# Finer context transposes and paced DMA issue on the sync queue

A Trainium2 kernel in raw Bass, reviewed for correctness before it was run.

## The reference

~~~python
import numpy as np
import jax
import jax.numpy as jnp
def _softmax(x, axis=-1):
    return jax.nn.softmax(x, axis=axis)
def _gelu(x):
    return jax.nn.gelu(x, approximate=True)
def _silu(x):
    return jax.nn.silu(x)
def _sigmoid(x):
    return jax.nn.sigmoid(x)
def _layernorm(x, axis=-1, eps=1e-05):
    m = jnp.mean(x, axis=axis, keepdims=True)
    v = jnp.var(x, axis=axis, keepdims=True)
    return (x - m) / jnp.sqrt(v + eps)
def _scatter_add(tgt, idx, src, axis=0):
    return tgt.at[idx].add(src)
def _segment_sum(src, seg, n):
    return jax.ops.segment_sum(src, seg, n)
kernel_name = 'mk_perceiver_d1_seqx_r2_420c5b'
def setup_inputs(seed: int=0):
    np.random.seed(seed)
    _w = jnp.asarray
    def _rec_inputs():
        import jax
        import jax.numpy as jnp
        _rk = jax.random.key(seed)
        x = -9.806e-05 + 1 * jax.random.normal(jax.random.fold_in(_rk, 1), (8, 64, 512), jnp.float32)
        _lenS = 64 - jax.random.randint(jax.random.fold_in(_rk, 7), (8,), 0, max(1, 64 // 4) + 1, jnp.int32)
        _lenS2 = 1601 - jax.random.randint(jax.random.fold_in(_rk, 8), (8,), 0, max(1, 1601 // 4) + 1, jnp.int32)
        _ctx_1024P = jax.random.normal(jax.random.fold_in(_rk, 11), (8, 16, 512), jnp.float32)
        _ctx_1024c = jax.random.dirichlet(jax.random.fold_in(_rk, 511), 0.3 * jnp.ones((16,), jnp.float32), (8, 1601))
        _ctx_1024t = jnp.einsum('bsk,bkd->bsd', _ctx_1024c, _ctx_1024P)
        _ctx_1024t = _ctx_1024t * jax.lax.rsqrt(jnp.mean(jnp.square(_ctx_1024t)) + 1e-12) * 0.953939
        ctx_1024 = -1.52775e-05 + 0.999936 * (_ctx_1024t + 0.3 * jax.random.normal(jax.random.fold_in(_rk, 611), (8, 1601, 512), jnp.float32))
        return (x, ctx_1024)
    x, ctx_1024 = _rec_inputs()
    def _L0_xattn_setup():
        import jax, jax.numpy as jnp
        import numpy as np
        D = 512
        NUM_ITERS = 3
        EPS = 1e-06
        SCALE = D ** (-0.5)
        def rmsnorm(x, w, eps=EPS):
            return x * jax.lax.rsqrt(jnp.mean(x * x, axis=-1, keepdims=True) + eps) * w
        def gru_cell(x, h, wih, whh, bih, bhh):
            gx = x @ wih.T + bih
            gh = h @ whh.T + bhh
            xr, xz, xn = jnp.split(gx, 3, axis=-1)
            hr, hz, hn = jnp.split(gh, 3, axis=-1)
            r = jax.nn.sigmoid(xr + hr)
            z = jax.nn.sigmoid(xz + hz)
            n = jnp.tanh(xn + r * hn)
            return (1.0 - z) * n + z * h
        key = jax.random.key(seed)
        ks = jax.random.split(key, 8)
        B, K, M, d = (8, 64, 2048, D)
        w_std = d ** (-0.5)
        return {'slots': jax.random.normal(ks[0], (B, K, d), jnp.float32), 'P': jax.random.normal(ks[1], (B, M, d), jnp.float32), 'Wq': jax.random.normal(ks[2], (d, d), jnp.float32) * w_std, 'Wk': jax.random.normal(ks[3], (d, d), jnp.float32) * w_std, 'Wv': jax.random.normal(ks[4], (d, d), jnp.float32) * w_std, 'gru_wih': jax.random.normal(ks[5], (3 * d, d), jnp.float32) * w_std, 'gru_whh': jax.random.normal(ks[6], (3 * d, d), jnp.float32) * w_std, 'gru_bih': jnp.zeros((3 * d,), jnp.float32), 'gru_bhh': jnp.zeros((3 * d,), jnp.float32), 'slot_norm_w': jnp.ones((d,), jnp.float32), 'input_norm_w': jnp.ones((d,), jnp.float32)}
    _L0_xattn_all = _L0_xattn_setup()
    _L0_xattn_in = {k: v for k, v in _L0_xattn_all.items() if k in ('Wq', 'Wk', 'Wv', 'gru_wih', 'gru_whh', 'gru_bih', 'gru_bhh', 'slot_norm_w', 'input_norm_w')}
    del _L0_xattn_all
    def _L0_attn_setup():
        import math
        import jax, jax.numpy as jnp
        import numpy as np
        HEADS = 16
        key = jax.random.key(seed)
        k1, k2, k3, k4, k5 = jax.random.split(key, 5)
        B, S, D = (2, 1024, 512)
        return {'x': jax.random.normal(k1, (B, S, D), dtype=jnp.float32), 'Wqkv': jax.random.normal(k2, (3 * D, D), dtype=jnp.float32) * (1.0 / math.sqrt(D)), 'bqkv': jax.random.normal(k3, (3 * D,), dtype=jnp.float32) * 0.02, 'Wo': jax.random.normal(k4, (D, D), dtype=jnp.float32) * (1.0 / math.sqrt(D)), 'bo': jax.random.normal(k5, (D,), dtype=jnp.float32) * 0.02}
    _L0_attn_all = _L0_attn_setup()
    _L0_attn_in = {k: v for k, v in _L0_attn_all.items() if k in ('Wqkv', 'bqkv', 'Wo', 'bo')}
    del _L0_attn_all
    def _L0_ffn_setup():
        import jax, jax.numpy as jnp
        import numpy as np
        BEST_K = 2
        def _expert(xf, w1, w3, w2):
            return jax.nn.silu(xf @ w1) * (xf @ w3) @ w2
        key = jax.random.key(seed)
        ks = jax.random.split(key, 9)
        E, S_sh, D, H = (8, 2, 512, 256)
        B, S = (2, 1024)
        w = lambda k, shape: jax.random.normal(k, shape, dtype=jnp.float32) * 0.02
        return {'x': jax.random.normal(ks[0], (B, S, D), dtype=jnp.float32), 'router_w': w(ks[1], (D, E)), 'router_b': jnp.zeros((E,), dtype=jnp.float32), 'routed_w1': w(ks[2], (E, D, H)), 'routed_w3': w(ks[3], (E, D, H)), 'routed_w2': w(ks[4], (E, H, D)), 'shared_w1': w(ks[5], (S_sh, D, H)), 'shared_w3': w(ks[6], (S_sh, D, H)), 'shared_w2': w(ks[7], (S_sh, H, D))}
    _L0_ffn_all = _L0_ffn_setup()
    _L0_ffn_in = {k: v for k, v in _L0_ffn_all.items() if k in ('router_w', 'router_b', 'routed_w1', 'routed_w3', 'routed_w2', 'shared_w1', 'shared_w3', 'shared_w2')}
    del _L0_ffn_all
    return {'x': x, 'ctx_1024': ctx_1024, 'L0_xattn_Wq': _L0_xattn_in['Wq'], 'L0_xattn_Wk': _L0_xattn_in['Wk'], 'L0_xattn_Wv': _L0_xattn_in['Wv'], 'L0_xattn_gru_wih': _L0_xattn_in['gru_wih'], 'L0_xattn_gru_whh': _L0_xattn_in['gru_whh'], 'L0_xattn_gru_bih': _L0_xattn_in['gru_bih'], 'L0_xattn_gru_bhh': _L0_xattn_in['gru_bhh'], 'L0_xattn_slot_norm_w': _L0_xattn_in['slot_norm_w'], 'L0_xattn_input_norm_w': _L0_xattn_in['input_norm_w'], 'L0_attn_Wqkv': _L0_attn_in['Wqkv'], 'L0_attn_bqkv': _L0_attn_in['bqkv'], 'L0_attn_Wo': _L0_attn_in['Wo'], 'L0_attn_bo': _L0_attn_in['bo'], 'L0_ffn_router_w': _L0_ffn_in['router_w'], 'L0_ffn_router_b': _L0_ffn_in['router_b'], 'L0_ffn_routed_w1': _L0_ffn_in['routed_w1'], 'L0_ffn_routed_w3': _L0_ffn_in['routed_w3'], 'L0_ffn_routed_w2': _L0_ffn_in['routed_w2'], 'L0_ffn_shared_w1': _L0_ffn_in['shared_w1'], 'L0_ffn_shared_w3': _L0_ffn_in['shared_w3'], 'L0_ffn_shared_w2': _L0_ffn_in['shared_w2']}
def reference(x, ctx_1024, L0_xattn_Wq, L0_xattn_Wk, L0_xattn_Wv, L0_xattn_gru_wih, L0_xattn_gru_whh, L0_xattn_gru_bih, L0_xattn_gru_bhh, L0_xattn_slot_norm_w, L0_xattn_input_norm_w, L0_attn_Wqkv, L0_attn_bqkv, L0_attn_Wo, L0_attn_bo, L0_ffn_router_w, L0_ffn_router_b, L0_ffn_routed_w1, L0_ffn_routed_w3, L0_ffn_routed_w2, L0_ffn_shared_w1, L0_ffn_shared_w3, L0_ffn_shared_w2):
    import jax
    import jax.numpy as jnp
    def _L0_xattn_ref(slots, P, Wq, Wk, Wv, gru_wih, gru_whh, gru_bih, gru_bhh, slot_norm_w, input_norm_w):
        import jax, jax.numpy as jnp
        import numpy as np
        D = 512
        NUM_ITERS = 3
        EPS = 1e-06
        SCALE = D ** (-0.5)
        def rmsnorm(x, w, eps=EPS):
            return x * jax.lax.rsqrt(jnp.mean(x * x, axis=-1, keepdims=True) + eps) * w
        def gru_cell(x, h, wih, whh, bih, bhh):
            gx = x @ wih.T + bih
            gh = h @ whh.T + bhh
            xr, xz, xn = jnp.split(gx, 3, axis=-1)
            hr, hz, hn = jnp.split(gh, 3, axis=-1)
            r = jax.nn.sigmoid(xr + hr)
            z = jax.nn.sigmoid(xz + hz)
            n = jnp.tanh(xn + r * hn)
            return (1.0 - z) * n + z * h
        Pn = rmsnorm(P, input_norm_w)
        k_proj = Pn @ Wk.T
        v_proj = Pn @ Wv.T
        for _ in range(NUM_ITERS):
            sn = rmsnorm(slots, slot_norm_w)
            q_proj = sn @ Wq.T
            scores = jnp.einsum('bkd,bmd->bkm', q_proj, k_proj) * SCALE
            attn = jax.nn.softmax(scores, axis=-2)
            attn = attn / (jnp.sum(attn, axis=-1, keepdims=True) + EPS)
            updates = jnp.einsum('bkm,bmd->bkd', attn, v_proj)
            slots = gru_cell(updates, slots, gru_wih, gru_whh, gru_bih, gru_bhh)
        return slots
    def _L0_attn_ref(x, Wqkv, bqkv, Wo, bo):
        import math
        import jax, jax.numpy as jnp
        import numpy as np
        HEADS = 16
        B, S, D = x.shape
        H = HEADS
        hd = D // H
        qkv = x @ Wqkv.T + bqkv
        qkv = qkv.reshape(B, H, S, 3 * hd)
        q, k, v = jnp.split(qkv, 3, axis=-1)
        scores = jnp.einsum('bhsd,bhtd->bhst', q, k) * (1.0 / math.sqrt(hd))
        attn = jax.nn.softmax(scores, axis=-1)
        vals = jnp.einsum('bhst,bhtd->bhsd', attn, v)
        vals = vals.reshape(B, S, D)
        return vals @ Wo.T + bo
    def _L0_ffn_ref(x, router_w, router_b, routed_w1, routed_w3, routed_w2, shared_w1, shared_w3, shared_w2):
        import jax, jax.numpy as jnp
        import numpy as np
        BEST_K = 2
        def _expert(xf, w1, w3, w2):
            return jax.nn.silu(xf @ w1) * (xf @ w3) @ w2
        B, S, D = x.shape
        T = B * S
        xf = x.reshape(T, D)
        logits = xf @ router_w + router_b
        topk_vals, topk_idx = jax.lax.top_k(logits, BEST_K)
        sparse = jnp.full_like(logits, -jnp.inf)
        sparse = sparse.at[jnp.arange(T)[:, None], topk_idx].set(topk_vals)
        gates = jax.nn.softmax(sparse, axis=-1)
        routed = jax.vmap(_expert, in_axes=(None, 0, 0, 0))(xf, routed_w1, routed_w3, routed_w2)
        routed_out = jnp.einsum('etd,te->td', routed, gates)
        shared_out = jax.vmap(_expert, in_axes=(None, 0, 0, 0))(xf, shared_w1, shared_w3, shared_w2).sum(axis=0)
        return (routed_out + shared_out).reshape(B, S, D)
    x = x + _L0_xattn_ref(_layernorm(x, axis=-1), ctx_1024, L0_xattn_Wq, L0_xattn_Wk, L0_xattn_Wv, L0_xattn_gru_wih, L0_xattn_gru_whh, L0_xattn_gru_bih, L0_xattn_gru_bhh, L0_xattn_slot_norm_w, L0_xattn_input_norm_w)
    x = x + _L0_attn_ref(_layernorm(x, axis=-1), L0_attn_Wqkv, L0_attn_bqkv, L0_attn_Wo, L0_attn_bo)
    x = x + _L0_ffn_ref(_layernorm(x, axis=-1), L0_ffn_router_w, L0_ffn_router_b, L0_ffn_routed_w1, L0_ffn_routed_w3, L0_ffn_routed_w2, L0_ffn_shared_w1, L0_ffn_shared_w3, L0_ffn_shared_w2)
    return x
_drawn_inputs = setup_inputs
def setup_inputs(seed=0):
    import zlib
    import numpy as np
    out = dict(_drawn_inputs(seed))
    spreads = {'L0_xattn_gru_bih': (0.0, 0.1),
     'L0_xattn_gru_bhh': (0.0, 0.1),
     'L0_xattn_slot_norm_w': (1.0, 0.6),
     'L0_xattn_input_norm_w': (1.0, 0.2),
     'L0_ffn_router_b': (0.0, 0.8)}
    factors = {'L0_attn_bqkv': 5.486,
     'L0_attn_bo': 3.748,
     'L0_ffn_router_w': 3.407,
     'L0_ffn_routed_w1': 3.013,
     'L0_ffn_routed_w3': 2.958,
     'L0_ffn_routed_w2': 2.958}
    for name, (base, spread) in spreads.items():
        noise = np.random.default_rng([zlib.crc32(name.encode()), seed]).standard_normal(out[name].shape)
        drawn = base * np.exp(spread * noise) if base else spread * noise
        out[name] = jnp.asarray(drawn.astype(out[name].dtype))
    for name, factor in factors.items():
        out[name] = (out[name] * factor).astype(out[name].dtype)
    return out
~~~

## The kernel before

This version passed the check below.

Parts that the change does not touch are left out, as marked.

~~~python
from contextlib import ExitStack
import concourse.bass as bass
from concourse import mybir
F32 = mybir.dt.float32
F16 = mybir.dt.float16
BF16 = mybir.dt.bfloat16
I32 = mybir.dt.int32
ALU = mybir.AluOpType
ACT = mybir.ActivationFunctionType
AX = mybir.AxisListType.X
P = 128
B, K, D, M = 8, 64, 512, 1601
DC = D // P
MT = -(-M // P)
TAIL = M - (MT - 1) * P
HALVES = 2 * MT
TURNS = ((0, 9), (9, 17), (17, HALVES))
ITERS = 3
PAIRS = B // 2
G3 = 3 * D
GC = G3 // P
ROWS = B * K
RT = ROWS // P
WS = 128.0
AS = 32768.0
SLOT_SCALE = float(D) ** -0.5
RMS_EPS = 1e-6
LN_EPS = 1e-5
HC = 16
HD = D // HC
HG = HC // 4
NJ = 3 * HG
GB = 8
HEAD_SCALE = float(HD) ** -0.5
NE, NS = 8, 2
HH = 2
GS = 4.0
MAGIC = 1597463007.0
CHUNKS = DC + HH
EARLY = 5
IN_PROJECT = 12
IN_HEADS = 28
ROOM = 10 * GB * 64 + DC * D
NB = (2 * ROWS) // P + NE - 1
class Steps:
    def __init__(self, eng, sem):
        self.eng, self.sem, self.base, self.n = eng, sem, 0, 0
    def __call__(self, ins):
        self.n += 1
        ins.then_inc(self.sem, 1)
        return self.n
    def after(self, n):
        self.eng.wait_ge(self.sem, self.base + n)
def rsqrt(dve, st, v, y, t):
    st.after(st(dve.tensor_scalar(y.bitcast(I32), v.bitcast(I32), -0.5, MAGIC, ALU.mult, ALU.add)))
    for _ in range(3):
        st.after(st(dve.tensor_tensor(t, y, y, ALU.mult)))
        st.after(st(dve.scalar_tensor_tensor(t, t, -0.5, v, ALU.mult, ALU.mult)))
        st.after(st(dve.scalar_tensor_tensor(y, t, 1.5, y, ALU.add, ALU.mult)))
def root_seed(dve, st, v, y, ready):
    dve.tensor_scalar(y.bitcast(I32), v.bitcast(I32), -0.5, MAGIC, ALU.mult, ALU.add).then_inc(ready, 1)
def rsqrt_on(pool, st, v, y, t, u, ready):
    st.after(st(pool.tensor_tensor(t, y, y, ALU.mult)))
    st.after(st(pool.tensor_tensor(t, t, v, ALU.mult)))
    st.after(st(pool.tensor_scalar(u, t, 0.375, -1.25, ALU.mult, ALU.add)))
    st.after(st(pool.tensor_tensor(t, t, u, ALU.mult)))
    st.after(st(pool.tensor_scalar(t, t, 1.875, None, ALU.add)))
    st.after(st(pool.tensor_tensor(y, y, t, ALU.mult)))
    st.after(st(pool.tensor_tensor(t, y, y, ALU.mult)))
    st.after(st(pool.tensor_tensor(t, t, v, ALU.mult)))
    st.after(st(pool.tensor_scalar(t, t, -0.5, 1.5, ALU.mult, ALU.add)))
    pool.tensor_tensor(y, y, t, ALU.mult).then_inc(ready, 1)
def layernorm(dve, st, src, dst, stats, mv, small, ready):
    for t in range(RT):
        n = st(dve.bn_stats(stats[:, t], src[:, t]))
    st.after(n)
    for t in range(RT):
        n = st(dve.bn_aggr(mv[:, t], stats[:, t]))
    st.after(n)
# ... lines 80 to 93 left out
def lo_at(t):
    return HALVES - 1 if t == MT - 1 else 2 * t + 2
def whh_hi_at(g):
    return max(2 * g - 1, 0)
# ... lines 98 to 101 left out
def recurrence(nc, c, dram, slots, rows, big, e):
    cleared = []
    with ExitStack() as ctx:
        def sb(name, shape, dt=F32):
            return ctx.enter_context(nc.sbuf_tensor(name, shape, dt))
        def sem(name):
            cleared.append(nc.alloc_semaphore(name=name))
# ... lines 109 to 111 left out
        def part(first, halves):
            return e.wall[:, first:first + halves].rearrange("p s d -> p (s d)")
        unit = [e.wall[:, u * HALVES:(u + 1) * HALVES] for u in range(2)] + [big.last]
        Bt = part(52, 24).rearrange("p (i c g) -> p i c g", i=2, c=DC)
        A = part(76, 8).rearrange("p (i c d) -> p i c d", i=2, c=DC)
# ... lines 117 to 127 left out
        h0_d = nc.dram_tensor("h0_scratch", [P, RT, DC, 2, K], F32)
        res_d = nc.dram_tensor("res_scratch", [P, RT, DC, 2, K], F32)
# ... lines 130 to 180 left out
        def result(b):
            return slots[:, b // 2, :, b % 2 * K:b % 2 * K + K] if b >= 6 else diff[b % 2]
        wqk_in, wv_in, small_in, bias_in, x_in, whh_in = (sem(n) for n in ("wqk_in", "wv_in", "small_in", "bias_in", "x_in", "whh_in"))
        wih_in = [sem(f"wih_in{g}") for g in range(3)]
        consts_done, picks, zeroed = sem("consts_done"), sem("picks"), sem("zeroed")
        vecs_turned, vecs_out, bias_out = sem("vecs_turned"), sem("vecs_out"), sem("bias_out")
        qkv_hi, qkv_split = sem("qkv_hi"), sem("qkv_split")
        turned, turned_hi, turned_lo = sem("turned"), sem("turned_hi"), sem("turned_lo")
        folded, folded_f32, folded_hi, folded_lo = (sem(n) for n in ("folded", "folded_f32", "folded_hi", "folded_lo"))
        whh_hi, whh_lo = sem("whh_hi"), sem("whh_lo")
        whh_turned = [sem(f"whh_turned{g}") for g in range(2)]
        xn_ready, xT_done, h0_ready = (sem(n) for n in ("xn_ready", "xT_done", "h0_ready"))
        h0_stored = sem("h0_stored")
        late_in = sem("late_in")
        vec_in = sem("vec_in")
        ctx_in = [sem(f"ctx_in{u}") for u in range(3)]
        tail_in, squares, normed, tile_high, tile_low = (sem(n) for n in (
            "tail_in", "squares", "normed", "tile_high", "tile_low"))
        tile_turned = [[sem(f"tile_turned{g}_{n}") for g in range(len(TURNS))] for n in range(2)]
        next_in = sem("next_in")
        stored = sems("stored")
        h_first, h_hi, h_sq, h_lo = sems("h_first"), sems("h_hi"), sems("h_sq"), sems("h_lo")
        sq_summed, q_done, q_split = sems("sq_summed"), sems("q_done"), sems("q_split")
        chunks_summed = sems("chunks_summed")
        seeded, rooted, rows_seeded = sems("seeded"), sems("rooted"), sem("rows_seeded")
        scored, shifted, expd = sems("scored"), sems("shifted"), sems("expd")
        attn_f32, attn_hi, attn_lo, attn_summed = sems("attn_f32"), sems("attn_hi"), sems("attn_lo"), sems("attn_summed")
        total_done = sems("total_done")
        updated, u_split, gated = sems("updated"), sems("u_split"), sems("gated")
        rz_tanh, cand_sum, cand_tanh, h_new = sems("rz_tanh"), sems("cand_sum"), sems("cand_tanh"), sems("h_new")
        dve_done, pool_done = sem("s_dve_done"), sem("s_pool_done")
        NF = DC + DC * 3
        DONE = RT - 1
        slot_bank, w_bank, x_bank_of = (0, 1, 4), (5, 4, 0, 1), (0, 1, 2)
        rows_n = slots.rearrange("p t c r -> p t (c r)")
        wqkv_in_rows = wqkv_rows(big)
        def wT_half(j, i):
            return big.wT[:, i, :, j * P:(j + 1) * P]
        ROUNDS = ITERS * PAIRS + 1
        def fold_dst(f, part):
            if f < DC:
                return A[:, part, f, :]
            g, dc = divmod(f - DC, DC)
            return Bt[:, part, dc, g * D:(g + 1) * D]
        def whh_raw(g):
            return whh_halves[:, 2 * g + 2:2 * g + 4].rearrange("p s d -> p (s d)").bitcast(F32)
        def squares_in(r, place):
            k, m = divmod(r, 3)
            spans = ({"w0": (0, 4), "w4": (4, 8), "w5": (8, 11), "w2": (11, MT)}, {"w5": (0, 3), "w2": (3, 9), "w3": (9, MT)}, {})[m]
            b = 2 * k + 1 + m
            return (b, *spans.get(place, (0, 0))) if 1 < b < B else (b, 0, 0)
        def tiles_in(r, place):
            k, m = divmod(r, 3)
            spans = ({"w2": (0, 2), "w3": (2, 4), "w7": (4, 8)}, {"w1": (8, 10), "w1b": (10, MT)},
                     {"w1": (0, 2), "w1b": (2, 5), "w4": (5, 7), "w2": (7, 11), "w3": (11, MT)})[m]
            b = 2 * k + (1, 1, 2)[m]
            return (b, *spans.get(place, (0, 0))) if 1 < b < B else (b, 0, 0)
        def norms_in(r, place):
            k, m = divmod(r, 3)
            b = {(1, "w7"): 2 * k + 2, (0, "w4"): 2 * k + 1}.get((m, place), B)
            return b if 1 < b < B else None
        block = ctx.enter_context(nc.Block())
        @block.sync
        def _(sp):
            def load_context(b, groups=(0, 1, 2)):
                n_rows = dram.ctx[b]
                for j in groups:
                    dst = unit[b % 3][:, 8 * j + 2:8 * j + 10].rearrange("p s d -> p (s d)").bitcast(F32)
                    sp.dma_start(dst, n_rows[4 * P * j:4 * P * (j + 1), :].rearrange("(p t) d -> p (t d)", t=4))\
                        .then_inc(ctx_in[b % 3], 16)
            def load_tail(b):
                sp.dma_start(tail[0:TAIL, :], dram.ctx[b][(MT - 1) * P:M, :]).then_inc(tail_in, 16)
            def turn_context(b):
                n = b % 2
                if b >= 2:
                    sp.wait_ge(scored[n], ITERS * (b // 2))
                for g, (first, end) in enumerate(TURNS):
                    highs, lows = before_half(end)
                    sp.wait_ge(tile_high, b * MT + highs)
                    sp.wait_ge(tile_low, b * MT + lows)
                    sp.dma_start_transpose(ctxT[n][:, DC * first:DC * end], unit[b % 3][:, first:end].rearrange("p s d -> p (s d)"))\
                        .then_inc(tile_turned[n][g], 16)
            sp.dma_start(wqkv_raw[0], dram.Wq.rearrange("(c p) d -> p c d", p=P)).then_inc(wqk_in, 16)
            sp.dma_start(wqkv_raw[1], dram.Wk.rearrange("(c p) d -> p c d", p=P)).then_inc(wqk_in, 16)
            sp.dma_start(w_in_row, dram.input_norm_w.partition_broadcast(P)).then_inc(small_in, 16)
            sp.dma_start(xr, dram.x.rearrange("b k d -> (b k) d").rearrange("(t p) d -> p t d", p=P)).then_inc(x_in, 16)
            sp.dma_start(wqkv_raw[2], dram.Wv.rearrange("(c p) d -> p c d", p=P)).then_inc(wv_in, 16)
            def load_wih(g):
                sp.dma_start(wih_raw[:, DC * g:DC * (g + 1)], dram.gru_wih[g * D:(g + 1) * D, :]
                             .rearrange("(c p) d -> p c d", p=P)).then_inc(wih_in[g], 16)
            load_wih(0)
            sp.wait_ge(zeroed, 2)
            load_context(0)
            load_tail(0)
            load_wih(1)
            load_wih(2)
            sp.dma_start(whh_halves[:, 2:2 * GC + 2].rearrange("p s d -> p (s d)").bitcast(F32).rearrange("p (c d) -> p c d", c=GC),
                         dram.gru_whh.rearrange("(c p) d -> p c d", p=P)).then_inc(whh_in, 16)
            sp.wait_ge(qkv_split, 2 * DC + 1)
            load_context(1, (0, 1))
            sp.wait_ge(turned, GC)
            turn_context(0)
            sp.wait_ge(tile_low, MT)
            load_tail(1)
            for g, (first, end, highs, lows) in enumerate(((0, 16, 9, 7), (16, 2 * GC, GC, GC))):
                if g == 0:
                    sp.wait_ge(h0_stored, 16)
                    sp.wait_ge(h_lo[1], 1)
                sp.wait_ge(whh_hi, highs)
                sp.wait_ge(whh_lo, lows)
                sp.dma_start_transpose(whhT[:, first:end].rearrange("p a c m -> p (a c) m"),
                                       whh_halves[:, first:end].rearrange("p s d -> p (s d)")).then_inc(whh_turned[g], 16)
            sp.wait_ge(folded, NF)
            load_context(2)
            for g in range(2):
                sp.wait_ge(whh_turned[g], 16)
            turn_context(1)
            sp.wait_ge(tile_low, 2 * MT)
            load_tail(2)
            for b in range(2, B):
                turn_context(b)
                if b + 1 < B:
                    sp.wait_ge(updated[b % 2], ITERS * (b // 2))
                    load_context(b + 1)
                    sp.wait_ge(tile_low, (b + 1) * MT)
                    load_tail(b + 1)
            sp.wait_ge(updated[1], ITERS * (PAIRS - 1))
            sp.dma_start(rows, dram.x.rearrange("b k d -> (b k) d").rearrange("(t p) d -> p t d", p=P)).then_inc(big.x_in, 16)
            for n in range(2):
                sp.wait_ge(stored[n], 16 * (PAIRS - 1))
            sp.dma_start(slots[:, 0:RT - 1].rearrange("p t c r -> p (t c r)"),
                         res_d[:, 0:RT - 1].rearrange("p t c n k -> p (t c n k)")).then_inc(big.res_in, 16)
            sp.wait_ge(scored[0], PAIRS * ITERS)
            load_wqkv(sp, dram, big)
            sp.wait_ge(scored[1], PAIRS * ITERS)
            for n in range(NS):
                load_expert(sp, dram.shared, n, e.raw[n], e.shared_in[n])
        @block.gpsimd
        def _(pool):
            for at, src in ((0, dram.slot_norm_w), (DC, dram.input_norm_w)):
                pool.dma_start(vec_rows[at:at + DC, :], src.rearrange("(c p) -> c p", p=P)).then_inc(vec_in, 16)
            pool.memset(c.ident32[:], 0.0).then_inc(consts_done, 1)
            pool.memset(c.ones32[:], 1.0).then_inc(consts_done, 1)
            pool.memset(bias_rows, 0.0).then_inc(zeroed, 1)
            pool.wait_ge(consts_done, 2)
            pool.affine_select(out=c.ident32[:], in_=c.ident32[:], compare_op=ALU.not_equal, fill=1.0,
                               base=0, pattern=[[-1, P]], channel_multiplier=1).then_inc(consts_done, 1)
            pool.memset(tail[:], 0.0).then_inc(zeroed, 1)
            pool.wait_ge(zeroed, 2)
            bih, bhh = (b.rearrange("(c p) -> c p", p=P) for b in (dram.gru_bih, dram.gru_bhh))
            for half in range(2):
                at = 32 * half
                for dst, src in ((0, bih[0:2 * DC]), (2 * DC, bhh[0:2 * DC]), (4 * DC, bhh[2 * DC:GC]), (5 * DC, bih[2 * DC:GC])):
                    pool.dma_start(bias_rows[at + dst:at + dst + src.shape[0], :], src).then_inc(bias_in, 16)
            pool.wait_ge(consts_done, 3)
            def one_of(first):
                return c.ident32[:, first:first + 2 * DC]
            for part, (first, others) in enumerate(((0, (2 * DC, 32, 32 + 2 * DC)), (4 * DC, (32 + 4 * DC,)))):
                pool.tensor_copy(c.pick[:, part], one_of(first)).then_inc(picks, 1)
                for k, other in enumerate(others):
                    pool.wait_ge(picks, 4 * part + k + 1)
                    pool.tensor_tensor(c.pick[:, part], c.pick[:, part], one_of(other), ALU.add).then_inc(picks, 1)
            st = Steps(pool, pool_done)
            def norms(b):
                pool.wait_ge(rows_seeded, b + 1)
                rsqrt_on(pool, st, ssq[:], rrow[:], rtmp[:], rpoly[:], normed)
            def slot_root(n, step):
                v, y, t, u = (root[n][:, j] for j in range(4))
                pool.wait_ge(seeded[n], step)
                rsqrt_on(pool, st, v, y, t, u, rooted[n])
            norms(0)
            slot_root(0, 1)
            pool.wait_ge(folded, NF)
            pool.dma_start(unit[1][:, 18:HALVES].rearrange("p s d -> p (s d)").bitcast(F32),
                           dram.ctx[1][8 * P:12 * P, :].rearrange("(p t) d -> p (t d)", t=4)).then_inc(late_in, 16)
            slot_root(1, 1)
            norms(1)
            slot_root(0, 2)
            for r in range(1, ROUNDS):
                if r > 1:
                    slot_root(1, r)
                for name in ("w4", "w7"):
                    if name == "w7" and r + 2 < ROUNDS:
                        slot_root(0, r + 2)
                    if norms_in(r, name) is not None:
                        norms(norms_in(r, name))
        @block.scalar
        def _(act):
            def raw_high(j, ec):
                act.activation(wqkv_s[j][:, 0, ec], wqkv_raw[j][:, ec], ACT.Copy, scale=WS).then_inc(qkv_hi, 1)
            def a_row(f):
                act.wait_ge(folded_f32, f + 1)
                act.copy(fold_dst(f, 0), f32row[:, f % 2]).then_inc(folded_hi, 1)
            def b_row(f):
                act.wait_ge(folded, f + 1)
                act.activation(fold_dst(f, 0), fold_bank(f), ACT.Copy, scale=w_in[:, f % DC:f % DC + 1]).then_inc(folded_hi, 1)
# ... lines 377 to 389 left out
            def squared(b, first, end):
                for t in range(first, end):
                    if t == 0:
                        act.wait_ge(ctx_in[b % 3], 16 * (3 * (b // 3) + 3 - (b % 3 == 1)))
                    if b == 1 and t == 8:
                        act.wait_ge(late_in, 16)
                    if t == MT - 1:
# ... lines 397 to 448 left out
            def one_round(r):
# ... lines 450 to 452 left out
                place(r, "w1b")
                if k >= 1 and m < 2 and 2 * k + 1 + m < B:
                    load_next(2 * k + 1 + m)
                if both:
# ... lines 457 to 526 left out
        def _(dve):
# ... lines 528 to 592 left out
            def softmax_shift(n, step):
                s = score[n][:, 0:MT * K].rearrange("p (t k) -> p t k", k=K)
                dve.wait_ge(scored[n], step)
                if step % ITERS == 1 and step > 1:
                    dve.wait_ge(stored[n], 16 * (step // ITERS))
                st.after(st(dve.tensor_reduce(rowmax[n], s, AX, ALU.max)))
# ... lines 599 to 645 left out
            def one_round(r):
# ... lines 647 to 653 left out
                else:
                    dve.wait_ge(big.x_in, 16)
                    for t in range(DONE):
                        add_slots(dve, big, e.psum[:, slot_bank[t]], rows, t)
# ... lines 658 to 716 left out
            a_low(3)
            dve.wait_ge(x_in, 16)
            for t in range(RT):
                n = st(dve.bn_stats(e.stats[:, t], xr[:, t]))
# ... lines 721 to 769 left out
        def _(pe):
# ... lines 771 to 787 left out
            def a_rows():
                for ec in range(DC):
                    pe.wait_ge(qkv_split, 2 * (ec + 1))
                    for f in range(DC):
                        passes = split_passes(lambda i: wqkv_s[0][:, i, ec, f * P:(f + 1) * P], lambda i: wqkv_s[1][:, i, ec, :])
                        for m, (a, b) in enumerate(passes):
                            mm = pe.matmul(a_bank(f), a, b, start=(ec == 0 and m == 0), stop=(ec == DC - 1 and m == 2))
                        if ec == DC - 1:
                            mm.then_inc(folded, 1)
# ... lines 797 to 838 left out
            def scores(n, step, first=0, end=MT):
# ... lines 840 to 842 left out
                for t in range(first, end):
                    for g in range(len(TURNS)):
                        if (t == 0 and g == 0) or (t > 0 and g > 0 and lo_at(t - 1) < TURNS[g - 1][1] <= lo_at(t)):
                            pe.wait_ge(tile_turned[n][g], (b // 2 + 1) * 16)
                    k = 0
                    for dc in range(DC):
# ... lines 849 to 875 left out
            def one_round(r):
# ... lines 877 to 880 left out
                if not both:
                    pe.wait_ge(big.res_in, 16)
                    pe.wait_ge(h_new[0], ITERS * PAIRS)
                    for t in range(DONE):
                        turn_rows(pe, c, e.psum[:, slot_bank[t]], rows_n[:, t], big.h_rows)
                    pe.wait_ge(big.wqkv_in, 12 * 16)
                    turn_rows(pe, c, e.psum[:, w_bank[0]], wqkv_in_rows[:, 0], big.turned)
                if r > 1:
# ... lines 889 to 896 left out
                    update(0, r + 1)
                    hidden_n(0)
                hidden_n(1)
                if both:
                    inputs(0, r + 1)
                else:
                    pe.wait_ge(big.x_rows, DONE)
                    for j in range(1, DC):
                        turn_rows(pe, c, e.psum[:, w_bank[j]], wqkv_in_rows[:, j], big.turned)
                update(1, r)
                if r + 2 < ROUNDS:
                    slot_squares(0, r + 2)
                    query(0, r + 2)
                inputs(1, r)
                if not both:
                    pe.wait_ge(big.turned_lo, DC)
                    for t in range(DONE):
                        pe.wait_ge(big.xn_ready, t + 1)
                        turn_rows(pe, c, e.psum[:, x_bank_of[t]], rows_n[:, t], big.x_turned)
            pe.wait_ge(consts_done, 3)
            pe.wait_ge(vec_in, 32)
            pe.transpose(gate[1][:, 1, 0:2 * DC], vec_rows, c.ident32[0:2 * DC, 0:2 * DC]).then_inc(vecs_turned, 1)
            a_rows()
            pe.wait_ge(vecs_out, 1)
            for t in range(8):
                turn(t)
            pe.wait_ge(folded_f32, DC)
            for t in range(RT):
                x_turned(t)
            for t in range(8, GC):
                turn(t)
            slot_squares(0, 1)
            query(0, 1)
            for i in range(GC):
                b_row(DC + i)
                if i == 9:
                    scores(0, 1)
            pe.wait_ge(folded_lo, NF)
            slot_squares(1, 1)
            query(1, 1)
            update(0, 1)
            pe.wait_ge(bias_out, 2)
            pe.wait_ge(picks, 6)
            pe.wait_ge(whh_turned[0], 16)
            biases(0, 0)
            hidden(0, 0, 7)
            pe.wait_ge(whh_turned[1], 16)
            hidden(0, 7, 8)
            hidden_n(0)
            inputs(0, 1)
            slot_squares(0, 2)
            query(0, 2)
            for r in range(1, ROUNDS):
                one_round(r)
    nc.clear_and_free_semaphores(cleared)
    nc.all_engine_barrier()
def wqkv_rows(big):
    return words(big.ctxT[0])[:, 0:NJ * D].rearrange("p (j d) -> p j d", j=NJ)
def load_wqkv(sp, dram, big):
    w_rows = dram.Wqkv.rearrange("(i ii s e) d -> ii s e i d", i=HG, ii=4, s=3)
    for s in range(3):
        for ii in range(4):
            sp.dma_start(wqkv_rows(big)[32 * ii:32 * ii + 32, HG * s:HG * s + HG, :], w_rows[ii, s]).then_inc(big.wqkv_in, 16)
def layernorm_tiles(dve, st, rows, xn, e, small, first, end):
    for t in range(first, end):
        n = st(dve.bn_stats(e.stats[:, t], rows[:, t]))
    st.after(n)
    for t in range(first, end):
        n = st(dve.bn_aggr(e.mv[:, t], e.stats[:, t]))
    st.after(n)
    var, rstd, tmp = (small[:, j, first:end] for j in range(3))
    st.after(st(dve.tensor_scalar(var, e.mv[:, first:end, 1], LN_EPS, None, ALU.add)))
    rsqrt(dve, st, var, rstd, tmp)
def norm_tile(dve, rows, xn, e, small, t, ready):
    dve.tensor_scalar(xn[:, t], rows[:, t], e.mv[:, t, 0:1], small[:, 1, t:t + 1], ALU.subtract, ALU.mult).then_inc(ready, 1)
def add_slots(dve, big, bank, rows, t):
    dve.wait_ge(big.h_rows, t + 1)
    dve.tensor_tensor(rows[:, t], bank, rows[:, t], ALU.add).then_inc(big.x_rows, 1)
def turn_rows(pe, c, bank, src, done):
    for dc in range(DC):
        mm = pe.transpose(bank[:, dc * P:(dc + 1) * P], src[:, dc * P:(dc + 1) * P], c.ident32[:])
    mm.then_inc(done, 1)
def w_high(act, big, bank, dst, j):
    act.wait_ge(big.turned, j + 1)
    act.activation(dst, bank.rearrange("p (c g) -> p c g", c=DC), ACT.Copy, scale=WS).then_inc(big.turned_hi, 1)
def w_low(dve, big, bank, dst, high, j):
    dve.wait_ge(big.turned_hi, j + 1)
    dve.scalar_tensor_tensor(dst, bank.rearrange("p (c g) -> p c g", c=DC), WS, high, ALU.mult, ALU.subtract).then_inc(big.turned_lo, 1)
def x_high(act, big, bank, t):
    act.wait_ge(big.x_turned, t + 1)
    act.copy(big.xT[:, 0, :, t * P:(t + 1) * P], bank.rearrange("p (c r) -> p c r", c=DC)).then_inc(big.x_hi, 1)
def x_low(dve, big, bank, t):
    dve.wait_ge(big.x_hi, t + 1)
    dve.tensor_tensor(big.xT[:, 1, :, t * P:(t + 1) * P], bank.rearrange("p (c r) -> p c r", c=DC),
                      big.xT[:, 0, :, t * P:(t + 1) * P], ALU.subtract).then_inc(big.x_lo, 1)
def side_by_side(src, k):
    return src[:, :, 64 * k:64 * k + 64].rearrange("e c (m r) -> e m c r", r=4)
def q_block(act, h, qT, k):
    if k >= 2:
        act.wait_ge(h.scored, k - 1)
    act.copy(h.q_heads[:, k % 2].rearrange("e m (c r) -> e m c r", r=4), side_by_side(qT, k)).then_inc(h.q_ready, 1)
def head_scores(pe, h, kT, k):
    pe.wait_ge(h.q_ready, k + 1)
    if k >= 2:
        pe.wait_ge(h.shifted, k - 1)
    for g in range(GB):
        for hd in range(2):
            t0 = 64 * k + 8 * g + 4 * hd
            mm = pe.matmul(h.score[64 * hd:64 * hd + 64, k % 2, g * 64:(g + 1) * 64], h.q_heads[:, k % 2, 2 * g + hd, :],
                           kT[:, :, t0:t0 + 4], start=True, stop=True)
    mm.then_inc(h.scored, 1)
def head_shift(dve, h, k):
    s = h.score[:, k % 2, :].rearrange("p (g k) -> p g k", k=64)
    dve.wait_ge(h.scored, k + 1)
    dve.tensor_reduce(h.stat[:, k % 2, 0], s, AX, ALU.max).then_inc(h.largest, 1)
    dve.wait_ge(h.largest, k + 1)
    dve.tensor_tensor(h.e[:, k % 2], s, h.stat[:, k % 2, 0].unsqueeze(2).to_broadcast([P, GB, 64]),
                      ALU.subtract).then_inc(h.shifted, 1)
def project_qkv(nc, c, dram, slots, rows, folded, woT, big, e, h):
    with ExitStack() as ctx:
        def sb(name, shape, dt=F32):
            return ctx.enter_context(nc.sbuf_tensor(name, shape, dt))
        def sem(name):
            return ctx.enter_context(nc.semaphore("p_" + name))
        bank = e.psum
# ... lines 1022 to 1033 left out
        LAST = RT - 1
        def turned_dst(j, part):
            if j < NJ:
                return wT[:, part, :, j * P:(j + 1) * P]
            return woT[:, part, :, (j - NJ) * P:(j - NJ + 1) * P]
        b_rows = dram.bqkv.rearrange("(i ii s e) -> s i ii e", i=HG, ii=4, s=3)
        AHEAD = 2 * DC
        def turn_bank(j):
            return bank[:, 4 + j % 4, :]
        def fold(eng, j, s, i, ii, landed):
            eng.dma_start(folded[s][:, 4 * i + ii, :], raw[32 * ii:32 * ii + 32, j, :]).then_inc(landed, 16)
        block = ctx.enter_context(nc.Block())
        @block.sync
        def _(sp):
# ... lines 1048 to 1052 left out
            for j in range(NJ):
                s, i = divmod(j, HG)
                sp.wait_ge(proj_out, j + 1)
                for ii in range(4 if s < 2 else 2):
                    fold(sp, j, s, i, ii, moved if s < 2 else big.v_moved)
            sp.wait_ge(e.zeroed, 16)
        @block.gpsimd
        def _(pool):
            pool.memset(nothing, 0.0).then_inc(cleared, 1)
            for j in range(2 * HG, NJ):
                pool.wait_ge(proj_out, j + 1)
                for ii in range(2, 4):
                    fold(pool, j, 2, j - 2 * HG, ii, big.v_too)
        @block.scalar
        def _(act):
            for s in range(3):
                act.dma_start(bias_rows[HG * s:HG * s + HG, :].rearrange("i (ii e) -> i ii e", ii=4),
                              b_rows[s]).then_inc(b_in, 16)
            def turned_high(j):
# ... lines 1072 to 1168 left out
def head_attention(nc, c, dram, slots, rows, folded, woT, big, e_all, h):
    qT, kT, vT = folded
    with ExitStack() as ctx:
        def sb(name, shape, dt=F32):
            return ctx.enter_context(nc.sbuf_tensor(name, shape, dt))
        def sem(name):
            return ctx.enter_context(nc.semaphore("t_" + name))
# ... lines 1176 to 1198 left out
        block = ctx.enter_context(nc.Block())
        def move_values(eng, t, ii):
            eng.dma_start(valsT[32 * ii:32 * ii + 32, :, t * P:(t + 1) * P],
                          vals[:, ii:HC:4, t * P:(t + 1) * P]).then_inc(moved[t], 16)
        @block.sync
        def _(sp):
# ... lines 1205 to 1210 left out
            for t in range(RT):
                sp.wait_ge(vals_out, 4 * (t + 1))
                for ii in range(4 if t + 1 < RT else 2):
                    move_values(sp, t, ii)
        @block.gpsimd
        def _(pool):
# ... lines 1217 to 1226 left out
        def _(act):
# ... lines 1228 to 1255 left out
            for k in range(B):
# ... lines 1257 to 1262 left out
                if k + 2 < B:
                    v_block(k + 2)
                if k >= 3 and k % 2 == 1:
                    vals_high((k - 3) // 2)
                if 2 <= k < B - 1:
                    wall_high(act, e_all, IN_PROJECT + k - 2, IN_PROJECT + k - 1)
            act.wait_ge(vals_out, 4 * RT)
            for ii in range(2, 4):
                move_values(act, RT - 1, ii)
            wall_high(act, e_all, IN_PROJECT + B - 3, IN_PROJECT + B - 1)
            for t in range(2):
# ... lines 1274 to 1278 left out
        def _(dve):
# ... lines 1280 to 1319 left out
            for k in range(B):
# ... lines 1321 to 1325 left out
                if k == 4:
# ... lines 1327 to 1329 left out
                    dve.scalar_tensor_tensor(e_all.rw16[:, :, 1], e_all.rw[:], WS, e_all.rw16[:, :, 0], ALU.mult, ALU.subtract)\
                        .then_inc(e_all.rw_lo, 1)
                if k >= 5 and k % 2 == 1:
                    add_y((k - 5) // 2)
                if k >= 1:
                    values_out(k - 1)
                if k >= 3 and k % 2 == 1:
                    vals_low((k - 3) // 2)
                if k >= 3:
# ... lines 1339 to 1349 left out
        def _(pe):
# ... lines 1351 to 1385 left out
            for k in range(B):
                turn_v(k)
                turn_probs(k)
                if k + 2 < B:
                    head_scores(pe, h, kT, k + 2)
                if k >= 4 and k % 2 == 0:
                    project((k - 4) // 2)
                values(k)
# ... lines 1394 to 1455 left out
def experts(nc, c, dram, rows, out, e):
    with ExitStack() as ctx:
        def sb(name, shape, dt=F32):
            return ctx.enter_context(nc.sbuf_tensor(name, shape, dt))
        def sem(name):
            return ctx.enter_context(nc.semaphore("e_" + name))
# ... lines 1462 to 1475 left out
        LAST = RT - 1
# ... lines 1477 to 1488 left out
        y_d = nc.dram_tensor("y_scratch", [NB * P, D], F32)
# ... lines 1490 to 1499 left out
        NSB = NS * RT
        NALL = NSB + NB
        LATE = 4
        FIRST = NSB - LATE
        NW = NE * CHUNKS
# ... lines 1505 to 1593 left out
        def _(dve):
# ... lines 1595 to 1676 left out
            for b in range(NALL + 2):
# ... lines 1678 to 1681 left out
                if 1 <= b <= NALL:
                    turned_low(b - 1)
                if b >= 2 and what(b - 2)[0] < 0 and what(b - 2)[1:] in drained:
                    shared_sum(what(b - 2)[2], b - 2)
                wall_low(dve, e, *chunks_in(b))
# ... lines 1687 to 1692 left out
        def _(pe):
# ... lines 1694 to 1727 left out
            def down(b):
# ... lines 1729 to 1731 left out
                if 0 <= k < RT:
                    pe.wait_ge(shared_out, 1 + max(i for i, d in enumerate(drained) if d[1] == k and RT * d[0] + k < FIRST))
                if k < 0 and b >= FIRST:
                    pe.wait_ge(y_copied, 1 + max(i for i in range(NB) if i % RT == t))
                if k >= RT:
                    pe.wait_ge(y_copied, k - RT + 1)
                n = 0
                for h in range(HH):
                    def w_half(i):
                        return shared_half(s, i, DC + h) if k < 0 else wall_half(owner_of[k], i, DC + h)
                    for a, w in split_passes(lambda i: gs[:, b % 2, i, h], w_half):
                        mm = pe.matmul(yb[:, t if k < 0 else k % RT], a, w, start=(n == 0 and (s == 0 or k >= 0 or RT + t >= FIRST)), stop=(n == 3 * HH - 1),
                                       skip_group_check=True)
                        n += 1
# ... lines 1746 to 1772 left out
def perceiver_kernel(nc, x, ctx_1024, Wq, Wk, Wv, gru_wih, gru_whh, gru_bih, gru_bhh, slot_norm_w, input_norm_w,
# ... lines 1774 to 1782 left out
    with ExitStack() as ctx:
        def sb(name, shape, dt):
            return ctx.enter_context(nc.sbuf_tensor(name, shape, dt))
        def sem(name):
            return ctx.enter_context(nc.semaphore(name))
# ... lines 1788 to 1791 left out
        big = Named()
        big.ctxT = [sb(f"ctxT{n}", [P, HALVES * DC, P], F16) for n in range(2)]
        big.last = sb("unit2", [P, HALVES, D], F16)
        in_last = big.last[:].rearrange("p s d -> p (s d)").bitcast(F32)
        rows = in_last[:, 0:RT * D].rearrange("p (t d) -> p t d", t=RT)
# ... lines 1797 to 1799 left out
        e.psum = ctx.enter_context(nc.psum_tensor("banks", [P, 8, 512], F32))
        e.free = (words(big.ctxT[0]), words(big.ctxT[1]), in_last[:, RT * D:])
        big.v_moved, big.v_too = sem("v_moved"), sem("v_moved_too")
        big.wqkv_in = sem("wqkv_in")
        big.h_rows, big.x_rows, big.xn_ready, big.x_turned, big.x_hi, big.x_lo = (sem(n) for n in (
            "h_rows", "x_rows", "x_normed", "x_turned", "x_hi", "x_lo"))
        big.turned, big.turned_hi, big.turned_lo = (sem(n) for n in ("w_turned", "w_turned_hi", "w_turned_lo"))
        big.wT = e.wall[:].rearrange("p s d -> p (s d)")[:, 0:2 * DC * G3].rearrange("p (i c g) -> p i c g", i=2, c=DC)
        big.xT = e.free[2][:, RT * D:2 * RT * D].bitcast(F16).rearrange("p (i c r) -> p i c r", i=2, c=DC)
        big.x_in = sem("x_again_in")
        big.res_in = sem("res_in")
        e.raw = [e.free[1][:, (n * CHUNKS + 1) * D:((n + 1) * CHUNKS + 1) * D] for n in range(NS)]
        e.xg_d = nc.dram_tensor("xg_scratch", [NB * P, 2 * D], F16)
# ... lines 1813 to 1839 left out
_INS = ['x', 'ctx_1024', 'L0_xattn_Wq', 'L0_xattn_Wk', 'L0_xattn_Wv', 'L0_xattn_gru_wih', 'L0_xattn_gru_whh',
# ... lines 1841 to 1843 left out
_OUTS = [((8, 64, 512), 'float32')]
def kernel(**inputs):
# ... lines 1846 to 1851 left out
    for name in _INS:
        a = _np.ascontiguousarray(inputs[name])
        arrays[f"in_{name}_dram"] = a
        args.append(nc.dram_tensor(f"in_{name}_dram", a.shape, _mybir.dt.from_np(a.dtype), kind="ExternalInput").ap())
    for i, (shape, dtype) in enumerate(_OUTS):
        dt = _mybir.dt.from_np(_np.dtype(dtype))
        args.append(nc.dram_tensor(f"out_{i}_dram", shape, dt, kind="ExternalOutput").ap())
# ... lines 1859 to 1863 left out
~~~

## The change

The change smooths the DMA traffic issued from the sync engine. Context transposes are cut from three pieces into six, each issued after the one before has landed, so that scoring can start on smaller pieces. The three loads of a context block are issued one after another from the third block on. The late reloads of `x` and the stored slots are waited for before the next transfer, and the twelve loads of `Wqkv` keep at most two outstanding.

~~~diff
--- before.py
+++ after.py
@@ -13,9 +13,9 @@
 DC = D // P
 MT = -(-M // P)
 TAIL = M - (MT - 1) * P
 HALVES = 2 * MT
-TURNS = ((0, 9), (9, 17), (17, HALVES))
+TURNS = ((0, 5), (5, 9), (9, 13), (13, 17), (17, 22), (22, HALVES))
 ITERS = 3
 PAIRS = B // 2
 G3 = 3 * D
 GC = G3 // P
@@ -243,9 +243,12 @@
         @block.sync
         def _(sp):
             def load_context(b, groups=(0, 1, 2)):
                 n_rows = dram.ctx[b]
+                before = 3 * (b // 3) - (b > 3 and b % 3 == 1)
                 for j in groups:
+                    if b >= 2 and j >= 1:
+                        sp.wait_ge(ctx_in[b % 3], 16 * (before + j))
                     dst = unit[b % 3][:, 8 * j + 2:8 * j + 10].rearrange("p s d -> p (s d)").bitcast(F32)
                     sp.dma_start(dst, n_rows[4 * P * j:4 * P * (j + 1), :].rearrange("(p t) d -> p (t d)", t=4))\
                         .then_inc(ctx_in[b % 3], 16)
             def load_tail(b):
@@ -257,8 +260,10 @@
                 for g, (first, end) in enumerate(TURNS):
                     highs, lows = before_half(end)
                     sp.wait_ge(tile_high, b * MT + highs)
                     sp.wait_ge(tile_low, b * MT + lows)
+                    if g >= 1:
+                        sp.wait_ge(tile_turned[n][g - 1], 16 * (b // 2 + 1))
                     sp.dma_start_transpose(ctxT[n][:, DC * first:DC * end], unit[b % 3][:, first:end].rearrange("p s d -> p (s d)"))\
                         .then_inc(tile_turned[n][g], 16)
             sp.dma_start(wqkv_raw[0], dram.Wq.rearrange("(c p) d -> p c d", p=P)).then_inc(wqk_in, 16)
             sp.dma_start(wqkv_raw[1], dram.Wk.rearrange("(c p) d -> p c d", p=P)).then_inc(wqk_in, 16)
@@ -305,13 +310,15 @@
                     sp.wait_ge(tile_low, (b + 1) * MT)
                     load_tail(b + 1)
             sp.wait_ge(updated[1], ITERS * (PAIRS - 1))
             sp.dma_start(rows, dram.x.rearrange("b k d -> (b k) d").rearrange("(t p) d -> p t d", p=P)).then_inc(big.x_in, 16)
+            sp.wait_ge(big.x_in, 16)
             for n in range(2):
                 sp.wait_ge(stored[n], 16 * (PAIRS - 1))
             sp.dma_start(slots[:, 0:RT - 1].rearrange("p t c r -> p (t c r)"),
                          res_d[:, 0:RT - 1].rearrange("p t c n k -> p (t c n k)")).then_inc(big.res_in, 16)
             sp.wait_ge(scored[0], PAIRS * ITERS)
+            sp.wait_ge(big.res_in, 16)
             load_wqkv(sp, dram, big)
             sp.wait_ge(scored[1], PAIRS * ITERS)
             for n in range(NS):
                 load_expert(sp, dram.shared, n, e.raw[n], e.shared_in[n])
@@ -955,8 +962,10 @@
 def load_wqkv(sp, dram, big):
     w_rows = dram.Wqkv.rearrange("(i ii s e) d -> ii s e i d", i=HG, ii=4, s=3)
     for s in range(3):
         for ii in range(4):
+            if 4 * s + ii >= 2:
+                sp.wait_ge(big.wqkv_in, 16 * (4 * s + ii - 1))
             sp.dma_start(wqkv_rows(big)[32 * ii:32 * ii + 32, HG * s:HG * s + HG, :], w_rows[ii, s]).then_inc(big.wqkv_in, 16)
 def layernorm_tiles(dve, st, rows, xn, e, small, first, end):
     for t in range(first, end):
         n = st(dve.bn_stats(e.stats[:, t], rows[:, t]))
~~~

## The check

The check is the build for the chip, then a run in the instruction-level simulator with its race detector on. The run must end, and the outputs must be finite and agree with the reference within bounds. The ways it can end:

A. it passes
B. a data race: two accesses to the same memory (SBUF, PSUM or DRAM) that nothing orders, a PSUM bank conflict among them
C. a semaphore race: a wait that different increments can meet, or an increment or clear that is not ordered with a wait and can change what the wait sees
D. deadlock or hang: instructions wait on each other for ever, whether the build finds the cycle, the simulator stops, or the run times out
E. NaN or inf turns up in an output or on the way
F. wrong values: finite, but they differ from the reference by more than the check allows
G. a read of memory that was never written or still holds another tile's data, or an access out of bounds
H. the build refuses the kernel: no space, an operand or instruction that the hardware rules do not allow, or a check of the builder such as low-precision accumulation
I. the chip stops the program with an error

## The review, before the run

Risk lies in the new waits and in everything indexed by `TURNS`. They are taken here from the least doubtful to the most.

**Segments against producers.** `MT` is 13 and `HALVES` is 26. The new segments 0-5, 5-9, 9-13, 13-17, 17-22 and 22-26 cover every half once. Each still waits on `before_half(end)` for `tile_high` and `tile_low`. That helper is not shown; if it counts halves below `end`, the even boundary 22 gives 12 highs and 10 lows, which is right.

**Scores against segments.** `lo_at` runs 2, 4, ..., 24, 25. The test `lo_at(t - 1) < TURNS[g - 1][1] <= lo_at(t)` gives these waits:
- t=0 waits on g0, t=2 on g1 (5 in (4,6]) and t=4 on g2 (9 in (8,10]).
- t=6 waits on g3 (13 in (12,14]), t=8 on g4 (17 in (16,18]) and t=10 on g5 (22 in (20,22]).

All six groups are waited on before use. The high half of a tile lies below its low half, so it is covered. Since PE waits on all six, `updated` still orders the transposes' reads before the unit is loaded again.

**Transpose chain.** `tile_turned[n][g - 1]` gains 16 per block of parity n, so `16 * (b // 2 + 1)` is the full count. Each group has its own semaphore, so only one DMA can meet each wait. Reuse of `ctxT[n]` is still guarded by `scored[n]`.

**Context loads.** Unit 1 receives only two increments on `ctx_in[1]` from block 1, because the third piece uses `late_in`.
- `before` is 0, 3, 2, 3, 6, 5 for b=2..7, which matches the 48, 32 or 80 already counted.
- The wait for `16 * (before + j)` comes with exactly j loads of this block issued, so nothing else is in flight on that semaphore. This is exact.

**`x_in` and `res_in`.** Each has one DMA and one full count. The new waits are safe.

**Deadlock.** Every new wait is for a DMA that the same queue has already issued. Such a DMA needs nothing further, so no cycle appears.

**Semaphore budget.** There are six more semaphores, about 110 in this stage plus the outer ones. That looks below the 256 on the core, of which some are reserved.

**`load_wqkv`.** This place deserves the least trust. For load i = `4 * s + ii` the code runs `sp.wait_ge(big.wqkv_in, 16 * (4 * s + ii - 1))`.
- At i=2, loads 0 and 1 are both outstanding on `big.wqkv_in`, and the wait asks for 16. Load 0's sixteen increments can meet it, or load 1's, or a mixture.
- At i=3, the wait for 32 comes with up to 48 issued. The same slack of one DMA continues to i=11, which waits for 160 with 176 issued.
- No wait orders the two completions. The Trainium skill's page "DMA: Bandwidth & Descriptors" says that completion on one issuing engine is not FIFO, and that two DMAs in flight on one semaphore can fill a count for each other.

No data depends on this wait. The twelve destinations are disjoint, and PE still waits for `12 * 16` before reading, so values and memory ordering are intact. The wait itself is still ambiguous, and a detector that judges semaphores on their own will report it.

The rest of the file avoids this form. `wih_in`, `whh_turned`, `tile_turned` and `moved[t]` have one semaphore per group, and ACT waits at t=0 for all of the block's loads on `ctx_in` rather than a third of them. The previous version waited on `wqkv_in` only at its total. What could save the change is a detector that treats DMAs of one queue as completing in order.

**Shapes and numerics.** Segments of 4 or 5 halves are still whole 128-column blocks in fp16, and no arithmetic changes.

Chances: A 30%, B 4%, C 56%, D 3%, E 1%, F 2%, G 1%, H 2%, I 1%.
Forecast: C

## The result

The version failed with a semaphore race.

~~~text
SemaphoreRace: SP (I-331) waits for semaphore $102 wqkv_in >= 16, which can be met by SP (I-328) (incremented it to 16) and also by SP (I-329) (incremented it to 32): on hardware the wait may pass after either.
~~~

## The repair

A later version passed the same check. Against the failing version:

~~~diff
--- before.py
+++ after.py
@@ -957,20 +957,20 @@
                 one_round(r)
     nc.clear_and_free_semaphores(cleared)
     nc.all_engine_barrier()
 def wqkv_rows(big):
     return words(big.ctxT[0])[:, 0:NJ * D].rearrange("p (j d) -> p j d", j=NJ)
 def load_wqkv(sp, dram, big):
     w_rows = dram.Wqkv.rearrange("(i ii s e) d -> ii s e i d", i=HG, ii=4, s=3)
     for s in range(3):
         for ii in range(4):
-            if 4 * s + ii >= 2:
-                sp.wait_ge(big.wqkv_in, 16 * (4 * s + ii - 1))
+            if ii % 2 == 0 and 4 * s + ii >= 2:
+                sp.wait_ge(big.wqkv_in, 16 * (4 * s + ii))
             sp.dma_start(wqkv_rows(big)[32 * ii:32 * ii + 32, HG * s:HG * s + HG, :], w_rows[ii, s]).then_inc(big.wqkv_in, 16)
 def layernorm_tiles(dve, st, rows, xn, e, small, first, end):
     for t in range(first, end):
         n = st(dve.bn_stats(e.stats[:, t], rows[:, t]))
     st.after(n)
     for t in range(first, end):
         n = st(dve.bn_aggr(e.mv[:, t], e.stats[:, t]))
     st.after(n)
     var, rstd, tmp = (small[:, j, first:end] for j in range(3))
~~~

## Why

**The lines.** The fault is in the two lines added to `load_wqkv`: `if 4 * s + ii >= 2:` and `sp.wait_ge(big.wqkv_in, 16 * (4 * s + ii - 1))`. All twelve loads end in `.then_inc(big.wqkv_in, 16)`, so they share one semaphore.

**The arithmetic.** Number the loads i = `4 * s + ii`, from 0 to 11. Before load i is issued, i loads have been issued and their full count is 16·i. The wait asks for 16·(i − 1), one load short of that.

The value 16 arises only at i = 2, that is s = 0, ii = 2. Exactly loads 0 and 1 precede it on `wqkv_in`. They must be the two increments in the message: I-328, which took the semaphore to 16, and I-329, which took it to 32. I-331 is the wait at i = 2.

No wait before that one holds load 1 back until load 0 has finished. Sixteen increments may therefore come from either load, or from a mixture of both. The tool says so: "on hardware the wait may pass after either". The later trips have the same form, with 32 wanted of 48 issued at i = 3, and 160 wanted of 176 at i = 11. The message names only the first.

**The repair.** Two lines change:
- `if ii % 2 == 0 and 4 * s + ii >= 2:` keeps waits only at i = 2, 4, 6, 8 and 10.
- `sp.wait_ge(big.wqkv_in, 16 * (4 * s + ii))` asks there for 32, 64, 96, 128 and 160.

At each of these points exactly i loads have been issued, so the wait wants everything outstanding. No smaller set of the increments can satisfy it, and the order of completion no longer matters.

This is a cure. The wait now has one meaning, and at most two loads are outstanding at any time. The failing form could not promise that: a mixed count lets the wait pass with loads 0 and 1 both unfinished, after which load 2 makes three. The cost is that loads go in pairs, each pair drained before the next, where the failing version meant to keep a sliding window of two. No run shows what that costs in time.

**What is unrelated.** The repair leaves alone the six-part `TURNS`, the `tile_turned[n][g - 1]` chain, the `before + j` waits in `load_context` and the waits on `big.x_in` and `big.res_in`. The later version passed with them, so none of them fails this check. The two `load_context` and `tile_turned` waits have the same purpose as the faulty one, but each asks for the full count issued so far on its semaphore.

**Not settled.** The evidence does not show whether the pacing in `load_wqkv` is needed at all. No run is shown with that wait left out, as in the earlier passing version, and the other changes kept. Giving each of two alternating loads its own semaphore would keep a sliding window of two; no run of that is shown either.

## On a chip

Probably no wrong data on a chip: the twelve destinations are disjoint, and the consumer shown waits for the total with `pe.wait_ge(big.wqkv_in, 12 * 16)`, so this rests on the code shown. What fails is the limit on loads in flight, because by the Trainium skill's page "DMA: Bandwidth & Descriptors" two DMAs on one semaphore can fill a count for each other. Nothing shown says that exceeding the limit does harm.

## The review in hindsight

The review was right in letter, line and trip. The deciding step was to set the count wanted against the count issued: "At i=2, loads 0 and 1 are both outstanding on `big.wqkv_in`, and the wait asks for 16." The message reports exactly that wait and those two increments.

It also kept two questions apart. It found the data safe through disjoint destinations and the `12 * 16` wait, and still judged the wait itself ambiguous. The 30% left on A rested on a detector that treats one queue's DMAs as completing in order, and the message rules that out.

Its clearing of the similar waits holds up too, since the repaired version keeps them all and passes. One small slip is real: for `load_context` it lists "the 48, 32 or 80 already counted" and leaves out 96 for b = 6, where `before` is 6. The conclusion is unaffected.

## What to carry to other kernels

When waits are added to pace DMAs that share a semaphore, write down for each wait the count it wants and the full count issued by then. A wait for less than the full count can be met by different DMAs when it needs some but not all of those in flight together, because two DMAs in flight on one semaphore can fill a count for each other. Either wait for everything issued, as the repair does in pairs, or give each DMA in flight its own semaphore, as the skill advises. Here the check reported such a wait although a later wait for the total protects the data.
